# A change to a kernel

A Trainium2 kernel in raw Bass. Each change is traced through the code before it is run; then its result is given, and at the end why.

## The inputs

From the reference program:

~~~python
kernel_name = 'mk_flamingo_gated_d2_seqx_r4_8584e7'
~~~

The reference program's inputs, by name, type and shape:

~~~text
x: float32 [8, 256, 512]
ctx_2048: float32 [8, 256, 512]
g_xattn: float32 [2]
g_ffn: float32 [2]
L0_xattn_Wi: float32 [1536, 16]
L0_xattn_bi: float32 [16]
L0_xattn_Wf: float32 [1536, 16]
L0_xattn_bf: float32 [16]
L0_xattn_ln_scale: float32 [512]
L0_ffn_w1: float32 [2048, 512]
L0_ffn_w2: float32 [2048, 512]
L0_ffn_w3: float32 [512, 2048]
L1_xattn_Wq: float32 [512, 2048]
L1_xattn_Wk: float32 [512, 512]
L1_xattn_Wv: float32 [512, 512]
L1_xattn_Wo: float32 [2048, 512]
L1_xattn_q_norm_w: float32 [128]
L1_xattn_k_norm_w: float32 [128]
L1_ffn_pweight: float32 [512, 512, 4]
L1_ffn_nweight: float32 [512, 512, 4]
L1_ffn_exps: float32 [4]
L1_ffn_bexps: float32 [4]
L1_ffn_mask_weight: float32 [4]
L1_ffn_scale: float32 [1]
L1_ffn_pbias: float32 [512, 4]
L1_ffn_nbias: float32 [512, 4]
L1_ffn_biasscale: float32 [1]
~~~

## The kernel

This version passes the check below. Parts that the changes do not touch are left out, as marked.

~~~python
from contextlib import ExitStack, contextmanager
import concourse.bass as bass
from concourse import mybir
DT = mybir.dt
F32, F32R, BF16 = DT.float32, DT.float32r, DT.bfloat16
ALU = mybir.AluOpType
ACT = mybir.ActivationFunctionType
AX = mybir.AxisListType
P = 128
B, S, E = 8, 256, 512
TPB = S // P
NT = B * TPB
EC = E // P
# ... lines 14 to 30 left out
class Core:
    def __init__(self, nc, ctx, t):
        self.nc, self.ctx, self.t = nc, ctx, t
        self.ident = self.sb(ctx, "ident", [P, P], F32)
# ... lines 35 to 38 left out
        self.bank = [ctx.enter_context(nc.psum_tensor(f"bank{i}", [P, 512], F32)) for i in range(8)]
# ... lines 40 to 62 left out
def constants(core):
    nc, t = core.nc, core.t
    with ExitStack() as ph:
# ... lines 66 to 73 left out
        def _(pool):
            pool.memset(core.ident[:], 0.0).then_inc(zeroed, 1)
# ... lines 76 to 79 left out
            for m in (core.ident, core.ident_bf):
# ... lines 81 to 88 left out
NKV, HD = 4, 128
# ... lines 90 to 93 left out
def phase1_setup(core, ph, w):
    nc, t = core.nc, core.t
    with ExitStack() as st:
# ... lines 97 to 102 left out
        zeroed, padded, hi_done, lo_done, made = (core.sem(f"p1w_{n}") for n in ("zeroed", "padded", "hi", "lo", "made"))
# ... lines 104 to 148 left out
        def _(act):
            act.wait_ge(padded, 2)
            act.activation(w["wg_hi"][:], wgp[:], ACT.Copy).then_inc(hi_done, 1)
            act.wait_ge(kl, 32)
            act.activation(w["wkv_hi"][:], wkv[:], ACT.Copy).then_inc(hi_done, 1)
def phase1(core, last_store=None):
    nc, t = core.nc, core.t
    with ExitStack() as ph:
        sb = lambda name, shape, dt=F32: core.sb(ph, name, shape, dt)
        w = {
# ... lines 159 to 163 left out
            "ms": sb("ms", [96, 2, S], BF16), "stack": sb("stack", [P, S]),
            "ones_row": sb("ones_row", [NH, S]), "v_aug": sb("v_aug", [P, 2, TPB, NH, VW]),
# ... lines 166 to 171 left out
        xT_hi, xT_lo, cT_hi, cT_lo = (sb(n, [P, 2, EC, S], F32R) for n in ("xT_hi", "xT_lo", "cT_hi", "cT_lo"))
        f_pre, n_abs, e_abs, l_abs, log_f, F, a_row, M_row, resid1, resid2 = (
            sb(n, [NH, S]) for n in ("f_pre", "n_abs", "e_abs", "l_abs", "log_f", "F_cum", "a_row", "M_row", "resid1", "resid2"))
        mid = sb("mid", [NH, S], BF16)
# ... lines 176 to 185 left out
        k_hat = sb("k_hat", [P, TPB, NKV, HD])
        k_ss, k_me, k_rs = (sb(n, [P, TPB * NKV]) for n in ("k_ss", "k_me", "k_rs"))
        kT_out = sb("kT_out", [P, NKV, S])
        v_out = sb("v_out", [P, TPB, E])
        ring = core.bank[0:2]
        small = core.bank[2]
        psE, psS, psH = core.bank[3:5], core.bank[5:7], core.bank[7]
        names = ("x_in ctx_in st chain pool_var pool_rstd xln_rdy tr hi lo gates g_abs g_exp g_ln ms_rdy stack_rdy "
                 "small_tr small_used en_rdy v_cp kv_mm kv_ev k_sq k_ms k_rs k_hat kt_tr kt_ev store E_mm D_rdy S_mm C_rdy "
# ... lines 195 to 199 left out
        def _(sp):
# ... lines 201 to 210 left out
            def store(b):
                sp.wait_ge(s["kt_ev"], 2 * (b + 1))
                sp.wait_ge(s["kv_ev"], 4 * (b + 1))
                fence(sp, s["sp_fence"])
                sp.dma_start(core.kT_d[bass.ds(b, 1), :, :].rearrange("a p n -> p (a n)"),
                             kT_out[:].rearrange("p a b -> p (a b)")).then_inc(s["store"], 16)
                sp.dma_start(core.v_d[bass.ds(b, 1), :, :].rearrange("a p n -> p (a n)"),
                             v_out[:].rearrange("p a b -> p (a b)")).then_inc(s["store"], 16)
                sp.wait_ge(s["store"], 32 * (b + 1))
                fence(sp, s["sp_fence"])
            load(0)
            def turn_i(i):
                load(i + 1)
                store(i)
# ... lines 225 to 227 left out
            store(B - 1)
        @block.vector
        def _(dve):
# ... lines 231 to 250 left out
            def lo_parts(b, p, fills):
                for f in fills:
                    dve.wait_ge(s["hi"], 4 * b + f + 1)
                    hi, lo = (xT_hi, xT_lo) if f < 2 else (cT_hi, cT_lo)
                    j = f % 2
                    dve.tensor_tensor(lo[:, p, :, j * P:(j + 1) * P], ring[f % 2][:].rearrange("p (c n) -> p c n", c=EC),
                                      hi[:, p, :, j * P:(j + 1) * P].bitcast(F32), ALU.subtract).then_inc(s["lo"], 1)
            def gate_rows(b, p):
                dve.wait_ge(s["gates"], b + 1)
                ch.link(dve.tensor_scalar(f_pre[:], small[32:32 + NH, 0:S], w["b_f"][32:32 + NH, :], None, ALU.add))
                dve.scalar_tensor_tensor(out=n_abs[:], in0=f_pre[:], scalar=-1.0, in1=f_pre[:], op0=ALU.mult,
                                         op1=ALU.min).then_inc(s["g_abs"], 1)
            def gate_scans(b, p):
                dve.wait_ge(s["g_ln"], b + 1)
                ch.link(dve.scalar_tensor_tensor(out=log_f[:], in0=f_pre[:], scalar=0.0, in1=l_abs[:], op0=ALU.min,
                                                 op1=ALU.subtract))
                ch.link(dve.tensor_tensor_scan(F[:], w["ones_row"][:], log_f[:], 0.0, ALU.mult, ALU.add))
                ch.link(dve.scalar_tensor_tensor(out=a_row[:], in0=small[0:NH, 0:S], scalar=w["b_i"][0:NH, :], in1=F[:],
                                                 op0=ALU.add, op1=ALU.subtract))
                ch.link(dve.tensor_tensor_scan(M_row[:], a_row[:], a_row[:], -3e38, ALU.max, ALU.max))
            def gate_parts(b, p):
                dve.wait_ge(s["small_tr"], b)
                dve.tensor_copy(w["stack"][0:NH, :], a_row[:])
                dve.scalar_tensor_tensor(out=w["stack"][32:32 + NH, :], in0=M_row[:], scalar=-1.0, in1=F[:], op0=ALU.mult,
                                         op1=ALU.subtract).then_inc(s["stack_rdy"], 1)
                ch.link(dve.tensor_scalar(w["ms"][0:NH, p, :], M_row[:], -1.0, None, ALU.mult))
                ch.link(dve.scalar_tensor_tensor(out=resid1[:], in0=M_row[:], scalar=-1.0, in1=w["ms"][0:NH, p, :],
                                                 op0=ALU.mult, op1=ALU.subtract))
                ch.link(dve.tensor_copy(mid[:], resid1[:]))
                dve.tensor_copy(w["ms"][32:32 + NH, p, :], mid[:])
                dve.tensor_tensor(w["ms"][64:64 + NH, p, :], resid1[:], mid[:], ALU.subtract).then_inc(s["ms_rdy"], 1)
            def key_stats(b, p):
                dve.wait_ge(s["k_sq"], b + 1)
                ch.link(dve.tensor_reduce(k_ss[:], k_sq[:].rearrange("p t n d -> p (t n) d"), AX.X, ALU.add))
                dve.tensor_scalar(k_me[:], k_ss[:], 1.0 / HD, RMS_EPS, ALU.mult, ALU.add).then_inc(s["k_ms"], 1)
            def weighted(b, p, h):
                dve.wait_ge(s["S_mm"], NH * b + h + 1)
                dve.wait_ge(s["D_rdy"], NH * b + h + 1)
                if h >= 2:
                    dve.wait_ge(s["CV_mm"], NH * b + h - 1)
                else:
                    dve.wait_ge(s["CV_mm"], NH * b)
                dve.scalar_tensor_tensor(out=C[:, h % 2, :], in0=psS[h % 2][:, 0:BLK], scalar=DH ** -0.5, in1=D[:, h % 2, :],
                                         op0=ALU.mult, op1=ALU.mult).then_inc(s["C_rdy"], 1)
            def head_norm(b, p):
                h4 = h_raw[:, p, :, :, :].rearrange("p t h d -> p (t h) d")
                dve.wait_ge(s["h_ev"], 4 * (b + 1))
                dve.wait_ge(s["e_n"], b + 1)
                hc.link(dve.scalar_tensor_tensor(out=n_abs_s[:], in0=h4[:, :, DH], scalar=-1.0, in1=h4[:, :, DH],
                                                 op0=ALU.mult, op1=ALU.max))
                hc.link(dve.scalar_tensor_tensor(out=n_den[:], in0=n_abs_s[:], scalar=MLSTM_EPS,
                                                 in1=e_norm_eps[:, p, :, :].rearrange("p t h -> p (t h)"), op0=ALU.add, op1=ALU.max))
                hc.link(dve.reciprocal(n_inv[:], n_den[:]))
                dve.wait_ge(s["h_out"], b)
                hc.link(dve.tensor_tensor(h_n[:], h4[:, :, 0:DH], n_inv[:].unsqueeze(2).to_broadcast([P, TPB * NH, DH]),
                                          ALU.mult))
                hc.link(dve.tensor_reduce(h_mu[:], h_n[:], AX.X, ALU.add))
                dve.scalar_tensor_tensor(out=h_n[:], in0=h_mu[:].unsqueeze(2).to_broadcast([P, TPB * NH, DH]), scalar=-1.0 / DH,
                                         in1=h_n[:], op0=ALU.mult, op1=ALU.add).then_inc(s["h_cent"], 1)
            def head_var(b, p):
                dve.wait_ge(s["h_sq"], b + 1)
                hc.link(dve.tensor_reduce(h_ss[:], h_sq[:], AX.X, ALU.add))
                dve.tensor_scalar(h_ve[:], h_ss[:], 1.0 / DH, MLSTM_EPS, ALU.mult, ALU.add).then_inc(s["h_var"], 1)
            def heads(b, p, nxt, prev):
                if prev is not None:
                    hc.start(NHC * prev)
                if nxt is not None:
                    ch.start(NCH * nxt)
                for h in range(NH):
                    if nxt is not None:
                        if h == 0:
                            layer_norm(nxt, 1 - p)
                        if h == 1:
                            normalised(nxt, 1 - p)
                        if h == 2:
# ... lines 326 to 343 stand in the diff
            layer_norm(0, 0)
            normalised(0, 0)
            lo_parts(0, 0, range(4))
            gate_rows(0, 0)
            gate_scans(0, 0)
            gate_parts(0, 0)
            key_stats(0, 0)
            assert ch.n == NCH, ch.n
            def turn_i(i):
                heads(2 * i + 1, 1, 2 * i + 2, 2 * i)
                heads(2 * i + 2, 0, 2 * i + 3, 2 * i + 1)
            heads(0, 0, 1, None)
            turn_i(0)
            with dve.Fori(1, B // 2 - 1) as i:
                turn_i(i)
            heads(B - 1, 1, None, B - 2)
            hc.start(NHC * (B - 1))
            head_norm(B - 1, 1)
            head_var(B - 1, 1)
            assert hc.n == NHC, hc.n
        @block.gpsimd
        def _(pool):
            def proj_a(b, p):
                pool.wait_ge(s["pool_var"], b + 1)
                pool.tensor_tensor(rstd[:], veps[:], core.neg_half[:, 0:TPB], ALU.pow).then_inc(s["pool_rstd"], 1)
            def value_copy(b, p):
                pool.wait_ge(s["ctx_in"], 16 * (b + 1))
                if not (isinstance(b, int) and b < 2):
                    pool.wait_ge(s["CV_mm"], NH * (b - 1))
                fence(pool, s["pool_fence"])
                pool.tensor_copy(w["v_aug"][:, p, :, :, 0:DH], ctx_in[:].rearrange("p t (h d) -> p t h d", h=NH)).then_inc(s["v_cp"], 1)
            def proj_b(b, p):
                pool.wait_ge(s["kv_ev"], 4 * b + 2)
                pool.tensor_tensor(k_sq[:], k_raw[:], k_raw[:], ALU.mult).then_inc(s["k_sq"], 1)
                pool.wait_ge(s["en_rdy"], b + 1)
                fence(pool, s["pool_fence"])
                pool.tensor_scalar(e_norm_eps[:, p, :, :], e_norm[:, p, :, :], MLSTM_EPS, None, ALU.add).then_inc(s["e_n"], 1)
                pool.wait_ge(s["k_ms"], b + 1)
                pool.tensor_tensor(k_rs[:], k_me[:], core.neg_half[:, 0:TPB * NKV], ALU.pow).then_inc(s["k_rs"], 1)
                pool.wait_ge(s["k_rs"], 2 * b + 1)
                pool.wait_ge(s["kt_tr"], 2 * b)
                kf = k_hat[:].rearrange("p t n d -> p (t n) d")
                pool.tensor_tensor(kf, k_raw[:].rearrange("p t n d -> p (t n) d"),
                                   k_rs[:].unsqueeze(2).to_broadcast([P, TPB * NKV, HD]), ALU.mult).then_inc(s["k_rs"], 1)
                pool.wait_ge(s["k_rs"], 2 * b + 2)
                pool.tensor_tensor(kf, kf, w["w_qk"][:].unsqueeze(1).to_broadcast([P, TPB * NKV, HD]),
                                   ALU.mult).then_inc(s["k_hat"], 1)
            def head_square(b):
                pool.wait_ge(s["h_cent"], b + 1)
                pool.tensor_tensor(h_sq[:], h_n[:], h_n[:], ALU.mult).then_inc(s["h_sq"], 1)
            def epilogue(b):
                pool.wait_ge(s["h_var"], b + 1)
                pool.tensor_tensor(h_rs[:], h_ve[:], neg_half32, ALU.pow).then_inc(s["h_cent2"], 1)
                pool.wait_ge(s["h_cent2"], 3 * b + 1)
                pool.tensor_tensor(h_n[:], h_n[:], h_rs[:].unsqueeze(2).to_broadcast([P, TPB * NH, DH]), ALU.mult).then_inc(s["h_cent2"], 1)
                pool.wait_ge(s["h_cent2"], 3 * b + 2)
                hx = h_n[:].rearrange("p (t h) d -> p t (h d)", t=TPB)
                pool.tensor_tensor(hx, hx, w["ln_g"][:].unsqueeze(1).to_broadcast([P, TPB, E]), ALU.mult).then_inc(s["h_cent2"], 1)
                pool.wait_ge(s["h_cent2"], 3 * b + 3)
                xs = core.x[:, bass.ds(TPB * b, TPB), :]
                pool.tensor_tensor(xs, xs, hx, ALU.add).then_inc(s["h_out"], 1)
            s["h_cent2"] = core.sem("p1_h_scaled")
            neg_half32 = core.neg_half[:, 0:1].to_broadcast([P, TPB * NH])
            def project(b, p, prev):
                proj_a(b, p)
                value_copy(b, p)
                if prev is not None:
                    head_square(prev)
                proj_b(b, p)
                if prev is not None:
                    epilogue(prev)
            def turn_i(i):
                project(2 * i + 2, 0, 2 * i)
                project(2 * i + 3, 1, 2 * i + 1)
            project(0, 0, None)
            project(1, 1, None)
            turn_i(0)
            with pool.Fori(1, B // 2 - 1) as i:
                turn_i(i)
            for b in (B - 2, B - 1):
                head_square(b)
                epilogue(b)
        @block.scalar
        def _(act):
            def hi_parts(b, p, fills):
                for f in fills:
                    act.wait_ge(s["tr"], 4 * b + f + 1)
                    hi = xT_hi if f < 2 else cT_hi
                    j = f % 2
                    act.activation(hi[:, p, :, j * P:(j + 1) * P], ring[f % 2][:].rearrange("p (c n) -> p c n", c=EC),
                                   ACT.Copy).then_inc(s["hi"], 1)
            def gate_log(b, p):
                act.wait_ge(s["g_abs"], b + 1)
                act.activation(e_abs[:], n_abs[:], ACT.Exp).then_inc(s["g_exp"], 1)
                act.wait_ge(s["g_exp"], b + 1)
                act.activation(l_abs[:], e_abs[:], ACT.Ln, bias=1.0).then_inc(s["g_ln"], 1)
            def kv_copy(b, p, fills):
                for f in fills:
                    act.wait_ge(s["kv_mm"], 4 * b + f + 1)
                    if f == 0:
                        act.wait_ge(s["k_hat"], b)
                    if f == 2:
                        act.wait_ge(s["store"], 32 * b)
                    dst = k_raw[:, f, :, :].rearrange("p n d -> p (n d)") if f < 2 else v_out[:, f - 2, :]
                    act.activation(dst, ring[f % 2][:], ACT.Copy).then_inc(s["kv_ev"], 1)
            def small_copy(b, p):
                act.wait_ge(s["small_tr"], b + 1)
                v = small[:, 256:512].rearrange("p (t n) -> p t n", t=TPB)
                act.activation(aT[:, p, :, :], v[:, :, 0:NH], ACT.Copy).then_inc(s["small_used"], 1)
# ... lines 453 to 465 stand in the diff
                    act.wait_ge(s["small_used"], b + 1)
                if h >= 2:
                    act.wait_ge(s["C_rdy"], NH * b + h - 1)
                else:
                    act.wait_ge(s["C_rdy"], NH * b)
                act.activation(D[:, h % 2, 0:S], psE[h % 2][:, 0:S], ACT.Exp, bias=aT[:, p, 0, h:h + 1])
                act.activation(D[:, h % 2, S:BLK], psE[h % 2][:, S:BLK], ACT.Exp, bias=aT[:, p, 1, h:h + 1]).then_inc(s["D_rdy"], 1)
            def h_copy(b, p, g):
                act.wait_ge(s["CV_mm"], NH * b + 4 * (g + 1))
                if g == 0 and not (isinstance(b, int) and b < 2):
                    act.wait_ge(s["h_cent"], b - 1)
                act.activation(h_raw[:, p, :, 4 * g:4 * g + 4, :],
                               psH[:, 0:TPB * 4 * VW].rearrange("p (t h d) -> p t h d", t=TPB, h=4), ACT.Copy).then_inc(s["h_ev"], 1)
            def heads(b, p, nxt):
                for h in range(NH):
                    if nxt is not None:
                        if h == 2:
# ... lines 483 to 498 stand in the diff
                h_copy(b, p, 3)
            hi_parts(0, 0, range(4))
# ... lines 501 to 507 stand in the diff
            turn_i(0)
            with act.Fori(1, B // 2 - 1) as i:
                turn_i(i)
            heads(B - 2, 0, B - 1)
            heads(B - 1, 1, None)
        @block.tensor
        def _(pe):
            def turn(b, p, fills):
                for f in fills:
                    if f < 2:
                        pe.wait_ge(s["kt_ev"], 2 * b)
                    else:
                        pe.wait_ge(s["lo"], 4 * b + f - 1)
                    if f == 0:
                        pe.wait_ge(s["xln_rdy"], b + 1)
                    if f == 2:
                        pe.wait_ge(s["ctx_in"], 16 * (b + 1))
                    src = xln if f < 2 else ctx_in
# ... lines 526 to 566 stand in the diff
                    pe.wait_ge(s["ms_rdy"], b + 1)
                pe.wait_ge(s["D_rdy"], NH * b + max(h - 1, 0))
                ms = w["ms"]
                pe.matmul(e[:, 0:S], w["sel"][:, h, :], ms[:, p, :], start=True, stop=True)
                pe.matmul(e[:, 0:P], core.ident_bf[:], w["mask"][:], start=False, stop=True, skip_group_check=True)
                pe.matmul(e[:, S:BLK], w["sel"][:, h, :], ms[:, p, P:S], start=True, stop=True, skip_group_check=True)
                pe.matmul(e[:, S:BLK], core.ident_bf[:], w["mask"][:], start=False, stop=True, skip_group_check=True).then_inc(s["E_mm"], 1)
                pe.wait_ge(s["C_rdy"], NH * b + max(h - 1, 0))
                c, r = h // 4, slice(32 * (h % 4), 32 * (h % 4) + 32)
                three(q[:, 0:S], [((cT_hi[r, p, c, 0:P], cT_lo[r, p, c, 0:P]), (xT_hi[r, p, c, :], xT_lo[r, p, c, :]))])
                three(q[:, S:BLK], [((cT_hi[r, p, c, P:S], cT_lo[r, p, c, P:S]), (xT_hi[r, p, c, P:S], xT_lo[r, p, c, P:S]))]
                      ).then_inc(s["S_mm"], 1)
            def values(b, p, h):
                pe.wait_ge(s["C_rdy"], NH * b + h + 1)
                if h % 4 == 0:
                    pe.wait_ge(s["h_ev"], 4 * b + h // 4)
                o = h % 4 * VW
                va = w["v_aug"]
                pe.matmul(psH[:, o:o + VW], C[:, h % 2, 0:P], va[:, p, 0, h, :], start=True, stop=True)
                o += 4 * VW
                pe.matmul(psH[:, o:o + VW], C[:, h % 2, P:S], va[:, p, 0, h, :], start=True, stop=False)
                pe.matmul(psH[:, o:o + VW], C[:, h % 2, S:BLK], va[:, p, 1, h, :], start=False, stop=True).then_inc(s["CV_mm"], 1)
# ... lines 589 to 607 stand in the diff
                values(b, p, NH - 1)
            turn(0, 0, range(4))
            gates(0, 0)
# ... lines 611 to 617 stand in the diff
            turn_i(0)
            with pe.Fori(1, B // 2 - 1) as i:
                turn_i(i)
            heads(B - 2, 0, B - 1)
            heads(B - 1, 1, None)
FF = 2048
FC = FF // P
SL = 512
NSL = FF // SL
def phase2_weights(core, w1T, w3T, w_scale):
    nc, t = core.nc, core.t
    with ExitStack() as st:
        win = [core.sb(st, f"w_in{g}", [P, FC, E], F32) for g in range(3)]
        asum = core.sb(st, "w_asum", [P, 4], F32)
        mean, inv = core.sb(st, "w_mean", [P, 4], F32), core.sb(st, "w_inv", [P, 4], F32)
        loaded = [core.sem(f"p2w_loaded{g}") for g in range(3)]
        summed, total, scaled, clipped, turned, ev_act, ev_dve, chain = (
            core.sem("p2w_" + n) for n in ("summed", "total", "scaled", "clipped", "turned", "ev_act", "ev_dve", "chain"))
        block = st.enter_context(nc.Block())
        ring = core.bank[0:4]
        FILLS = 3 * FC
        def w3_view(g):
            return win[g][:].rearrange("p a b -> p (a b)").rearrange("p (o f) -> p o f", o=EC)
        def evac(f):
            src = ring[f % 4][:].rearrange("p (c n) -> p c n", c=EC)
            g, r = f // FC, f % FC
            if g < 2:
                return w1T[:, :, g * FF + r * P:g * FF + (r + 1) * P], src
            return w3T[:, 4 * (r % 4):4 * (r % 4) + 4, (r // 4) * P:(r // 4 + 1) * P], src
        @block.sync
        def _(sp):
            for g, name in enumerate(("L0_ffn_w1", "L0_ffn_w2")):
                sp.dma_start(win[g][:], t[name].rearrange("(r p) e -> p r e", p=P)).then_inc(loaded[g], 16)
            sp.dma_start(w3_view(2), t["L0_ffn_w3"].rearrange("(r p) f -> p r f", p=P)).then_inc(loaded[2], 16)
        @block.vector
        def _(dve):
            ch = Chain(dve, chain)
            for g in range(3):
                dve.wait_ge(loaded[g], 16)
                dve.tensor_reduce(asum[:, g:g + 1], flat(win[g][:]), AX.X, ALU.add, apply_absolute_value=True).then_inc(summed, 1)
            dve.wait_ge(total, 1)
            ch.link(dve.tensor_scalar(mean[:, 0:3], core.bank[7][:, 0:3], 1.0 / (FF * E), QEPS, ALU.mult, ALU.max))
            ch.link(dve.reciprocal(inv[:, 0:3], mean[:, 0:3]))
            dve.tensor_scalar(w_scale[:, 0:3], mean[:, 0:3], 1.0 / QMAX, None, ALU.mult)
            for g in range(3):
                for q in range(4):
                    v = flat(win[g][:])[:, q * 2048:(q + 1) * 2048]
                    ch.link(dve.tensor_scalar(v, v, inv[:, g:g + 1], 1.0, ALU.mult, ALU.min))
                    dve.tensor_scalar(v, v, -1.0, ROUND, ALU.max, ALU.add).then_inc(clipped, 1)
                for f in range(g * FC, (g + 1) * FC):
                    if f % 2:
                        dve.wait_ge(turned, f + 1)
                        dve.tensor_scalar(*evac(f), -ROUND, None, ALU.add).then_inc(ev_dve, 1)
        @block.scalar
        def _(act):
            for f in range(0, FILLS, 2):
                act.wait_ge(turned, f + 1)
                out, src = evac(f)
                act.activation(out, src, ACT.Copy, bias=-ROUND).then_inc(ev_act, 1)
        @block.tensor
        def _(pe):
            pe.wait_ge(summed, 3)
            pe.matmul(core.bank[7][:, 0:3], core.ones[:], asum[:, 0:3], start=True, stop=True).then_inc(total, 1)
            for f in range(FILLS):
                g, r = f // FC, f % FC
                if f >= 4:
                    pe.wait_ge(ev_dve if f % 2 else ev_act, (f - 4) // 2 + 1)
                pe.wait_ge(clipped, 4 * g + (r // 4 if g < 2 else r // 4) + 1)
                for c in range(4):
                    src = win[g][:, r, c * P:(c + 1) * P] if g < 2 else w3_view(2)[:, r // 4, (4 * (r % 4) + c) * P:(4 * (r % 4) + c + 1) * P]
                    mm = pe.transpose(ring[f % 4][:, c * P:(c + 1) * P], src, core.ident[:])
                mm.then_inc(turned, 1)
def phase2(core):
    nc, t = core.nc, core.t
    with ExitStack() as ph:
# ... lines 693 to 709 left out
        psA, psB, ring, psO, psX = core.bank[0:4:2], core.bank[1:4:2], core.bank[4:6], core.bank[6], core.bank[7]
# ... lines 711 to 727 left out
        def _(dve):
# ... lines 729 to 776 left out
            def h_evac(n, fills):
                for f in fills:
                    dve.wait_ge(s["h_tr"], 4 * n + f + 1)
                    dve.tensor_scalar(hT[:, 4 * f:4 * f + 4, :], ring[f % 2][:].rearrange("p (c n) -> p c n", c=4), -ROUND, None,
# ... lines 781 to 785 left out
            def body(n, p, prev, nxt):
                if prev is not None:
# ... lines 788 to 790 left out
                if prev is not None:
                    h_evac(prev, (2, 3))
                product(n, p, 2)
                if nxt is not None:
                    norm(nxt, 1 - p)
                product(n, p, 3)
                if nxt is not None:
                    scale(nxt, 1 - p)
                    x_evac(nxt, 1 - p)
                if prev is not None:
# ... lines 801 to 836 left out
        def _(act):
            def y_round(n):
                act.wait_ge(s["cq"], n + 1)
                act.wait_ge(s["x_tr"], n)
                act.activation(y[:], xc[:], ACT.Copy, scale=cq[:], bias=ROUND).then_inc(s["y"], 1)
# ... lines 842 to 853 left out
            def h_round(n, p, q):
                act.wait_ge(s["c3"], n + 1)
                v = h[:, p, q * SL:(q + 1) * SL]
                act.activation(v, v, ACT.Copy, scale=c3[:], bias=ROUND).then_inc(s["yh"], 1)
            def h_evac(n, fills):
                for f in fills:
                    act.wait_ge(s["h_tr"], 4 * n + f + 1)
                    act.activation(hT[:, 4 * f:4 * f + 4, :], ring[f % 2][:].rearrange("p (c n) -> p c n", c=4), ACT.Copy,
                                   bias=-ROUND).then_inc(s["ev_act"], 1)
            def body(n, p, prev, nxt):
                silu(n, p, 0)
                if prev is not None:
# ... lines 866 to 868 left out
                if prev is not None:
# ... lines 870 to 878 left out
                if nxt is not None:
# ... lines 880 to 893 left out
        def _(pe):
            def x_turn(n, p):
                pe.wait_ge(s["y"], n + 1)
                pe.wait_ge(s["x_ev"], n)
                for c in range(EC):
                    mm = pe.transpose(psX[:, c * P:(c + 1) * P], y[:, c * P:(c + 1) * P], core.ident[:])
                mm.then_inc(s["x_tr"], 1)
            def up(n, p, k):
# ... lines 902 to 907 left out
                for c in range(EC):
                    mm = pe.matmul(psA[k % 2][:], xqT[:, p, c, :], w1T[:, c, k * SL:(k + 1) * SL], start=(c == 0), stop=(c == EC - 1))
                mm.then_inc(s["a_mm"], 1)
# ... lines 911 to 914 left out
                for c in range(EC):
                    mm = pe.matmul(psB[k % 2][:], xqT[:, p, c, :], w1T[:, c, FF + k * SL:FF + (k + 1) * SL], start=(c == 0),
                                   stop=(c == EC - 1))
                mm.then_inc(s["b_mm"], 1)
            def h_turn(n, p):
                for f in range(4):
# ... lines 921 to 926 left out
                    for c in range(4):
                        mm = pe.transpose(ring[f % 2][:, c * P:(c + 1) * P], h[:, p, (4 * f + c) * P:(4 * f + c + 1) * P], core.ident[:])
                    mm.then_inc(s["h_tr"], 1)
            def down(n):
# ... lines 931 to 933 left out
                for c in range(FC):
                    mm = pe.matmul(psO[:], hT[:, c, :], w3T[:, c, :], start=(c == 0), stop=(c == FC - 1))
                mm.then_inc(s["o_mm"], 1)
            def body(n, p, prev, nxt):
                up(n, p, 0)
                up(n, p, 1)
                if prev is not None:
# ... lines 941 to 943 left out
                if nxt is not None:
                    x_turn(nxt, 1 - p)
                if prev is not None:
# ... lines 947 to 959 left out
GH = QH // NKV
U = TPB * NKV
GD = GH * HD
def phase3_weights(core, wq_hi, wq_lo, wo_hi, wo_lo):
    nc, t = core.nc, core.t
    with ExitStack() as st:
# ... lines 966 to 982 left out
        def _(act):
            for g in range(2):
                act.wait_ge(loaded, 16 * (g + 1))
                for src, hi, _ in parts(g):
                    act.activation(hi, src, ACT.Copy).then_inc(hi_s, 1)
        @block.vector
        def _(dve):
            k = 0
            for g in range(2):
                dve.wait_ge(loaded, 16 * (g + 1))
                for src, hi, lo in parts(g):
                    k += 1
                    dve.wait_ge(hi_s, k)
                    dve.tensor_tensor(lo, src, hi.bitcast(F32), ALU.subtract).then_inc(lo_s, 1)
def phase3(core):
    nc, t = core.nc, core.t
    with ExitStack() as ph:
# ... lines 1000 to 1008 left out
        k_in, v_in = sb("k_in", [P, NKV, S]), sb("v_in", [P, TPB, NKV, HD])
        k_hi, k_lo = (sb(n, [P, NKV, S], F32R) for n in ("k_hi", "k_lo"))
# ... lines 1011 to 1016 left out
        pr = sb("pr", [P, GH, S])
# ... lines 1018 to 1032 left out
        def _(sp):
# ... lines 1034 to 1046 left out
            def store(n, p):
# ... lines 1048 to 1055 left out
            def turn_b(b):
                load_kv(b + 1)
                store(2 * b, 0)
                load_x(2 * b + 2, 0)
                store(2 * b + 1, 1)
# ... lines 1061 to 1064 left out
            store(NT - 2, 0)
            store(NT - 1, 1)
        @block.vector
        def _(dve):
# ... lines 1069 to 1124 left out
            def unit(b, k, last, first=False):
# ... lines 1126 to 1130 left out
                if not (first and k == 0) and k % NKV == 0:
# ... lines 1132 to 1166 left out
        def _(pool):
# ... lines 1168 to 1179 left out
            def scale_probs(u):
                pool.wait_ge(s["rden"], u + 1)
                pool.tensor_tensor(pr[:], pr[:], rden[:].unsqueeze(2).to_broadcast([P, GH, S]), ALU.mult).then_inc(s["norm"], 1)
# ... lines 1183 to 1209 left out
        def _(act):
            def x_high(n):
                act.wait_ge(s["x_tr"], n + 1)
                act.activation(xT_hi[:], psT[:].rearrange("p (c n) -> p c n", c=EC), ACT.Copy).then_inc(s["x_hi"], 1)
            def kv_high(b, g):
# ... lines 1215 to 1218 left out
                act.activation(k_hi[:, g, :], k_in[:, g, :], ACT.Copy).then_inc(s["kv_hi"], 1)
                if not (isinstance(b, int) and b < 1):
                    act.wait_ge(s["o_mm"], U * (b - 1) + NKV + g + 1)
                act.activation(v_hi[:, :, g, :], v_in[:, :, g, :], ACT.Copy).then_inc(s["kv_hi"], 1)
            def q_copy(u):
# ... lines 1224 to 1226 left out
                act.activation(flat(q_raw[:]), psQ[:], ACT.Copy).then_inc(s["q_raw"], 1)
            def q_high(u):
                act.wait_ge(s["q_tr"], u + 1)
                act.wait_ge(s["s_mm"], 2 * u)
                act.activation(qT_hi[:], psT[:].rearrange("p (h n) -> p h n", h=GH), ACT.Copy).then_inc(s["q_hi"], 1)
            def exps(u, p):
# ... lines 1233 to 1235 left out
                for h in range(GH):
                    last = act.activation(pr[:, h, :], psS[h // 2][:, (h % 2) * S:(h % 2 + 1) * S], ACT.Exp,
                                          bias=nbias[:, h:h + 1], scale=q_scale[:, p, h:h + 1], accum_out=den[:, h:h + 1])
                last.then_inc(s["exp"], 1)
            def p_high(u):
                for j in range(TPB):
# ... lines 1242 to 1244 left out
                    act.activation(pT_hi[:, j, :], psP[j][:], ACT.Copy).then_inc(s["p_hi"], 1)
            def o_high(u):
                act.wait_ge(s["o_mm"], u + 1)
                act.wait_ge(s["g_mm"], u)
                act.activation(flat(oT_hi[:]), psO[:], ACT.Copy).then_inc(s["o_hi"], 1)
# ... lines 1250 to 1281 left out
        def _(pe):
            def three(out, pairs, start=True, stop=True):
                n, k = len(pairs) * 3, 0
                for (lh, ll), (rh, rl) in pairs:
                    for a_, b_ in ((lh, rh), (lh, rl), (ll, rh)):
                        mm = pe.matmul(out, a_, b_, start=(start and k == 0), stop=(stop and k == n - 1))
                        k += 1
                return mm
            def x_turn(n, q_before):
                pe.wait_ge(s["xln"], n + 1)
                pe.wait_ge(s["q_lo"], q_before)
                for c in range(EC):
                    mm = pe.transpose(psT[:, c * P:(c + 1) * P], xln[:, c * P:(c + 1) * P], core.ident[:])
                mm.then_inc(s["x_tr"], 1)
            def q_project(u, n, g):
                pe.wait_ge(s["x_lo"], n + 1)
                pe.wait_ge(s["q_raw"], u)
                pairs = [((xT_hi[:, c, :], xT_lo[:, c, :]), (wq_hi[:, c, g * GD:(g + 1) * GD], wq_lo[:, c, g * GD:(g + 1) * GD]))
                         for c in range(EC)]
                three(psQ[:], pairs).then_inc(s["q_mm"], 1)
            def q_turn(u, x_before):
# ... lines 1303 to 1305 left out
                for h in range(GH):
                    mm = pe.transpose(psT[:, h * P:(h + 1) * P], q_raw[:, h, :], core.ident[:])
                mm.then_inc(s["q_tr"], 1)
            def scores(u, b, g):
# ... lines 1310 to 1312 left out
                for j in range(2):
                    for h in (2 * j, 2 * j + 1):
                        mm = three(psS[j][:, (h % 2) * S:(h % 2 + 1) * S],
                                   [((qT_hi[:, h, :], qT_lo[:, h, :]), (k_hi[:, g, :], k_lo[:, g, :]))])
                    mm.then_inc(s["s_mm"], 1)
            def p_turn(u):
                pe.wait_ge(s["norm"], u + 1)
                pe.wait_ge(s["p_lo"], 2 * u)
                for j in range(TPB):
                    for h in range(GH):
                        mm = pe.transpose(psP[j][:, h * P:(h + 1) * P], pr[:, h, j * P:(j + 1) * P], core.ident[:])
                    mm.then_inc(s["p_tr"], 1)
            def attend(u, b, g):
# ... lines 1326 to 1328 left out
                pairs = [((v_hi[:, j, g, :], v_lo[:, j, g, :]), (pT_hi[:, j, :], pT_lo[:, j, :])) for j in range(TPB)]
                three(psO[:], pairs).then_inc(s["o_mm"], 1)
            def out_project(u, n, g):
# ... lines 1332 to 1334 left out
                pairs = [((oT_hi[:, h, :], oT_lo[:, h, :]), (wo_hi[:, GH * g + h, :], wo_lo[:, GH * g + h, :])) for h in range(GH)]
                mm = three(psY[:], pairs, start=(g == 0), stop=(g == NKV - 1))
                mm.then_inc(s["g_mm"], 1)
            def unit(b, k, last, first=False):
# ... lines 1339 to 1343 left out
                if not (first and k == 0):
# ... lines 1345 to 1369 left out
def phase4(core, out):
    nc, t = core.nc, core.t
    with ExitStack() as ph:
# ... lines 1373 to 1375 left out
        with ExitStack() as st:
# ... lines 1377 to 1382 left out
            load_p, load_n, load_v, load_b, th, cfs, dchain, summed, turned, hi_s, lo_s, sg = (
                core.sem("p4w_" + n) for n in ("load_p", "load_n", "load_v", "load_b", "tanh", "coef", "chain", "summed", "turned", "hi", "lo", "sign"))
# ... lines 1385 to 1397 left out
            def _(act):
# ... lines 1399 to 1406 left out
                for f in range(EC):
                    act.wait_ge(turned, f + 1)
                    act.activation(w_hi[:, :, f * P:(f + 1) * P], core.bank[f][:].rearrange("p (c n) -> p c n", c=EC), ACT.Copy).then_inc(hi_s, 1)
# ... lines 1410 to 1440 left out
            def _(pe):
                for f in range(EC):
                    pe.wait_ge(summed, f + 1)
                    for c in range(EC):
                        mm = pe.transpose(core.bank[f][:, c * P:(c + 1) * P], wsum[:, f, c * P:(c + 1) * P], core.ident[:])
                    mm.then_inc(turned, 1)
# ... lines 1447 to 1450 left out
        names = ["x_in0", "x_in1", "x_out0", "x_out1"] + "bn fence fence_dve veps rstd xln x_b tr hi lo y_mm y".split()
# ... lines 1452 to 1454 left out
        def _(sp):
            def store(i, p):
# ... lines 1457 to 1462 left out
            def turn_i(i):
# ... lines 1464 to 1468 left out
                for p in range(2):
                    store(i, p)
# ... lines 1471 to 1473 left out
            for p in range(2):
                store(NT // 2 - 1, p)
# ... lines 1476 to 1478 left out
        def _(dve):
# ... lines 1480 to 1492 left out
            def low(i, p):
                n = 2 * i + p
                dve.wait_ge(s["hi"], n + 1)
                dve.tensor_tensor(xT_lo[:, p, :, :], psT[p][:].rearrange("p (c n) -> p c n", c=EC),
                                  xT_hi[:, p, :, :].bitcast(F32), ALU.subtract).then_inc(s["lo"], 1)
# ... lines 1498 to 1504 left out
            def pair(i, nxt):
                for p in range(2):
                    low(i, p)
                if nxt is not None:
# ... lines 1509 to 1536 left out
        def _(act):
            def turn_i(i):
                for p in range(2):
# ... lines 1540 to 1542 left out
                    act.activation(xT_hi[:, p, :, :], psT[p][:].rearrange("p (c n) -> p c n", c=EC), ACT.Copy).then_inc(s["hi"], 1)
# ... lines 1544 to 1547 left out
        def _(pe):
            def turn(i, p):
                n = 2 * i + p
                pe.wait_ge(s["xln"], n + 1)
                pe.wait_ge(s["lo"], 2 * i)
                for c in range(EC):
                    mm = pe.transpose(psT[p][:, c * P:(c + 1) * P], xln[:, p, c * P:(c + 1) * P], core.ident[:])
                mm.then_inc(s["tr"], 1)
            def product(i, p):
                n = 2 * i + p
                pe.wait_ge(s["lo"], n + 1)
                pe.wait_ge(s["y"], 2 * i)
                k = 0
                for c in range(EC):
                    for a_, b_ in ((xT_hi, w_hi), (xT_hi, w_lo), (xT_lo, w_hi)):
                        mm = pe.matmul(psY[p][:], a_[:, p, c, :], b_[:, c, :], start=(k == 0), stop=(k == 3 * EC - 1))
                        k += 1
                mm.then_inc(s["y_mm"], 1)
            turn(0, 0)
            turn(0, 1)
            def turn_i(i):
                for p in range(2):
                    product(i, p)
                for p in range(2):
                    turn(i + 1, p)
# ... lines 1573 to 1586 left out
def build(nc, shapes, upto=4):
    t = {n: nc.dram_tensor(f"in_{n}", list(s), F32, kind="ExternalInput").ap() for n, s in shapes.items()}
    y = nc.dram_tensor("out_y", [B, S, E], F32, kind="ExternalOutput").ap()
    out = y.rearrange("b (t p) e -> (b t) p e", p=P)
    with ExitStack() as ctx:
        core = Core(nc, ctx, t)
        core.kT_d = nc.dram_tensor("kT_scratch", [B, P, NKV * S], F32).ap()
        core.v_d = nc.dram_tensor("v_scratch", [B, P, TPB * E], F32).ap()
        core.x_d = nc.dram_tensor("x_scratch", [NT, P, E], F32).ap()
        core.x3_d = nc.dram_tensor("x3_scratch", [NT, P, E], F32).ap()
# ... lines 1597 to 1634 left out
~~~

## The check

Each version is built for the chip and then run in the instruction-level simulator with its race detector on. The run must end, and the outputs must be finite and agree with the reference within bounds. A version can fail by a data race, a semaphore race, a deadlock, NaN or inf, wrong values, a read of memory that it has not written, or a refusal by the build. The simulator fills memory that was never written with NaN and refuses most reads of bytes that still belong to an earlier tile. The race detector takes semaphore waits and drains, with what follows from them, as order. Queue order serves between TensorE's matmuls and transposes, except in the row-tile case below; on another engine it does not order a compute instruction's write after an earlier compute instruction's read, whatever the distance. It also counts as data races, when nothing orders them, two engines on one PSUM bank and 32-partition quadrant, reads included; two matmuls from different row tiles of one tiling mode into one bank and quadrant; and two Pool instructions in which different Q7 cores both read or both write the same 16 partitions, the cores being counted from each operand's start partition. A wait on an engine's compute instruction covers its earlier compute instructions. Most reads of SBUF or PSUM bytes last written under another tensor's name are refused, padding included.

## Change 1, to the kernel above

~~~diff
--- before.py
+++ after.py
@@ -326,18 +326,18 @@
                             lo_parts(nxt, 1 - p, (0, 1))
                         if h == 3:
                             lo_parts(nxt, 1 - p, (2, 3))
-                        if h == 5:
+                        if h == 6:
                             gate_rows(nxt, 1 - p)
-                        if h == 6:
+                        if h == 7:
                             gate_scans(nxt, 1 - p)
-                        if h == 7:
+                        if h == 8:
                             gate_parts(nxt, 1 - p)
-                        if h == 9:
+                        if h == 11:
                             key_stats(nxt, 1 - p)
                     if prev is not None:
                         if h == 4:
                             head_norm(prev, 1 - p)
-                        if h == 8:
+                        if h == 9:
                             head_var(prev, 1 - p)
                     weighted(b, p, h)
             ch.start(0)
@@ -453,13 +453,12 @@
                 if not (isinstance(b, int) and b < 2):
                     act.wait_ge(s["h_cent"], b - 1)
                 act.activation(e_norm[:, p, :, :], v[:, :, 32:32 + NH], ACT.Exp).then_inc(s["en_rdy"], 1)
-            def kT_copy(b, p):
-                for f in range(2):
-                    act.wait_ge(s["kt_tr"], 2 * b + f + 1)
-                    if f == 0:
-                        act.wait_ge(s["store"], 32 * b)
-                    act.activation(kT_out[:, :, f * P:(f + 1) * P], ring[f % 2][:].rearrange("p (n t) -> p n t", n=NKV),
-                                   ACT.Copy).then_inc(s["kt_ev"], 1)
+            def kT_copy(b, p, f):
+                act.wait_ge(s["kt_tr"], 2 * b + f + 1)
+                if f == 0:
+                    act.wait_ge(s["store"], 32 * b)
+                act.activation(kT_out[:, :, f * P:(f + 1) * P], ring[f % 2][:].rearrange("p (n t) -> p n t", n=NKV),
+                               ACT.Copy).then_inc(s["kt_ev"], 1)
             def decay(b, p, h):
                 act.wait_ge(s["E_mm"], NH * b + h + 1)
                 if h == 0:
@@ -483,16 +482,17 @@
                             hi_parts(nxt, 1 - p, (0, 1))
                         if h == 3:
                             hi_parts(nxt, 1 - p, (2, 3))
-                        if h == 5:
+                        if h == 6:
                             gate_log(nxt, 1 - p)
-                        if h == 6:
-                            kv_copy(nxt, 1 - p, (0, 1))
-                        if h == 9:
-                            kv_copy(nxt, 1 - p, (2, 3))
-                        if h == 11:
+                        if h in (8, 9):
+                            kv_copy(nxt, 1 - p, (h - 8,))
+                        if h == 12:
                             small_copy(nxt, 1 - p)
-                        if h == 14:
-                            kT_copy(nxt, 1 - p)
+                            kv_copy(nxt, 1 - p, (2,))
+                        if h == 15:
+                            kv_copy(nxt, 1 - p, (3,))
+                    if h in (1, 2):
+                        kT_copy(b, p, h - 1)
                     decay(b, p, h)
                     if h >= 5 and h % 4 == 1:
                         h_copy(b, p, h // 4 - 1)
@@ -501,7 +501,6 @@
             gate_log(0, 0)
             kv_copy(0, 0, range(4))
             small_copy(0, 0)
-            kT_copy(0, 0)
             def turn_i(i):
                 heads(2 * i, 0, 2 * i + 1)
                 heads(2 * i + 1, 1, 2 * i + 2)
@@ -526,41 +525,44 @@
                     for c in range(EC):
                         mm = pe.transpose(ring[f % 2][:, c * P:(c + 1) * P], src[:, f % 2, c * P:(c + 1) * P], core.ident[:])
                     mm.then_inc(s["tr"], 1)
-            def three(out, pairs):
-                n = len(pairs) * 3
-                k = 0
-                for (lh, ll), (rh, rl) in pairs:
-                    for a_, b_ in ((lh, rh), (lh, rl), (ll, rh)):
-                        mm = pe.matmul(out, a_, b_, start=(k == 0), stop=(k == n - 1))
-                        k += 1
+            def three(out, pairs, first=0, end=None):
+                passes = [ab for (lh, ll), (rh, rl) in pairs for ab in ((lh, rh), (lh, rl), (ll, rh))]
+                for k in range(first, len(passes) if end is None else end):
+                    mm = pe.matmul(out, *passes[k], start=(k == 0), stop=(k == len(passes) - 1))
                 return mm
-            def gates(b, p):
-                pe.wait_ge(s["lo"], 4 * b + 4)
-                pe.wait_ge(s["en_rdy"], b)
+            GATE_PASSES, KV_PASSES = 3 * 2 * EC, 3 * EC
+            def gates(b, p, first=0, end=GATE_PASSES):
+                if first == 0:
+                    pe.wait_ge(s["lo"], 4 * b + 4)
+                    pe.wait_ge(s["en_rdy"], b)
                 pairs = [((w["wg_hi"][:, c, :], w["wg_lo"][:, c, :]), (xT_hi[:, p, c, :], xT_lo[:, p, c, :])) for c in range(EC)]
                 pairs += [((w["wg_hi"][:, EC + c, :], w["wg_lo"][:, EC + c, :]), (cT_hi[:, p, c, :], cT_lo[:, p, c, :])) for c in range(EC)]
-                three(small[:, 0:S], pairs).then_inc(s["gates"], 1)
-            def kv(b, p, f):
+                mm = three(small[:, 0:S], pairs, first, end)
+                if end == GATE_PASSES:
+                    mm.then_inc(s["gates"], 1)
+            def kv(b, p, f, first=0, end=KV_PASSES):
                 g, j = f // 2, f % 2
-                if f >= 2:
-                    pe.wait_ge(s["kv_ev"], 4 * b + f - 1)
-                else:
-                    pe.wait_ge(s["lo"], 4 * b + 3 + f)
+                if first == 0:
+                    if f >= 2:
+                        pe.wait_ge(s["kv_ev"], 4 * b + f - 1)
+                    else:
+                        pe.wait_ge(s["lo"], 4 * b + 3 + f)
                 pairs = [((cT_hi[:, p, c, j * P:(j + 1) * P], cT_lo[:, p, c, j * P:(j + 1) * P]),
                           (w["wkv_hi"][:, g, c, :], w["wkv_lo"][:, g, c, :])) for c in range(EC)]
-                three(ring[f % 2][:], pairs).then_inc(s["kv_mm"], 1)
+                mm = three(ring[f % 2][:], pairs, first, end)
+                if end == KV_PASSES:
+                    mm.then_inc(s["kv_mm"], 1)
             def small_turn(b, p):
                 pe.wait_ge(s["stack_rdy"], b + 1)
                 for j in range(TPB):
                     mm = pe.transpose(small[:, 256 + P * j:256 + P * (j + 1)], w["stack"][:, j * P:(j + 1) * P], core.ident[:])
                 mm.then_inc(s["small_tr"], 1)
-            def key_turn(b, p):
+            def key_turn(b, p, f):
                 pe.wait_ge(s["k_hat"], b + 1)
-                for f in range(2):
-                    pe.wait_ge(s["kv_ev"], 4 * b + 3 + f)
-                    for n in range(NKV):
-                        mm = pe.transpose(ring[f][:, n * P:(n + 1) * P], k_hat[:, f, n, :], core.ident[:])
-                    mm.then_inc(s["kt_tr"], 1)
+                pe.wait_ge(s["kv_ev"], 4 * b + 3 + f)
+                for n in range(NKV):
+                    mm = pe.transpose(ring[f][:, n * P:(n + 1) * P], k_hat[:, f, n, :], core.ident[:])
+                mm.then_inc(s["kt_tr"], 1)
             def scores(b, p, h):
                 e, q = psE[h % 2], psS[h % 2]
                 if h == 0:
@@ -589,19 +591,24 @@
             def heads(b, p, nxt):
                 pe.wait_ge(s["v_cp"], b + 1)
                 for h in range(NH):
+                    if h < 2:
+                        key_turn(b, p, h)
                     if nxt is not None:
-                        if h == 2:
-                            turn(nxt, 1 - p, (0, 1))
-                        if h == 3:
-                            turn(nxt, 1 - p, (2, 3))
-                        if h == 4:
-                            gates(nxt, 1 - p)
-                        if 5 <= h < 9:
-                            kv(nxt, 1 - p, h - 5)
-                        if h == 10:
+                        if h in (2, 3):
+                            turn(nxt, 1 - p, (2 * h - 4, 2 * h - 3))
+                        if h in (4, 5):
+                            gates(nxt, 1 - p, GATE_PASSES // 2 * (h - 4), GATE_PASSES // 2 * (h - 3))
+                        if h == 6:
+                            kv(nxt, 1 - p, 0, 0, 8)
+                        if h == 7:
+                            kv(nxt, 1 - p, 0, 8, KV_PASSES)
+                            kv(nxt, 1 - p, 1, 0, 4)
+                        if h == 8:
+                            kv(nxt, 1 - p, 1, 4, KV_PASSES)
+                        if 9 <= h < 15:
+                            kv(nxt, 1 - p, 2 + (h - 9) // 3, 4 * ((h - 9) % 3), 4 * ((h - 9) % 3 + 1))
+                        if h == 11:
                             small_turn(nxt, 1 - p)
-                        if h == 13:
-                            key_turn(nxt, 1 - p)
                     scores(b, p, h)
                     if h >= 1:
                         values(b, p, h - 1)
@@ -611,7 +618,6 @@
             for f in range(4):
                 kv(0, 0, f)
             small_turn(0, 0)
-            key_turn(0, 0)
             def turn_i(i):
                 heads(2 * i, 0, 2 * i + 1)
                 heads(2 * i + 1, 1, 2 * i + 2)
~~~

### Trace

1. The diff, in order.
 - DVE `heads`: `gate_rows`, `gate_scans`, `gate_parts`, `key_stats` and `head_var` move to h = 6, 7, 8, 11 and 9.
 - ACT `kT_copy` takes one fill `f` (`kt_tr`, `store`, `kt_ev`, ring banks 0 and 1, `kT_out`).
 - ACT `heads`: `gate_log` at 6; `kv_copy` fills 0 and 1 at 8 and 9; `small_copy` plus fill 2 at 12; fill 3 at 15; `kT_copy(b, p, h - 1)` at h = 1, 2, now for the current b. The prologue call is dropped.
 - PE `three`, `gates` and `kv` take pass ranges (bank 2, ring banks; `gates`, `kv_mm`). `key_turn` takes one fill.
 - PE `heads`: `key_turn(b, p, h)` at h = 0, 1; `gates` split over 4 and 5; `kv` pieces over 6 to 14; `small_turn` at 11. The prologue `key_turn(0, 0)` is dropped.

2. Do the split pass ranges cover each product once? EC = 4, so GATE_PASSES = 24 and KV_PASSES = 12. Gates run 0..12 at h = 4 and 12..24 at h = 5. kv fill 0 runs 0..8 and 8..12; fill 1 runs 0..4 and 4..12. For h = 9, 10, 11 the fill is 2 with 0..4, 4..8, 8..12; for h = 12, 13, 14 it is 3 with the same ranges. `start` is true only at k == 0 and `stop` only at k == 11 or 23. The increment comes once, at the full end. Coverage is complete.

3. Does anything clear the accumulation bits of an open group? Between the gate halves PE runs `scores` (banks 3 to 6) and `values` (bank 7), not bank 2. `small_turn` at h = 11 writes bank 2 after gates ended at h = 5. At h = 7, kv fills 0 and 1 use ring banks 0 and 1, which are separate. At h = 11, fill 2 ends in bank 0 while `small_turn` uses bank 2. The Trainium skill's page on PSUM confines a first matmul's clearing to its own 2 KiB bank, so no open sum is lost.

4. Are the ring banks free when kv writes them? Fill 0 begins after `lo >= 4b + 3` and fill 1 after `lo >= 4b + 4`, as the DVE readers finish. Fill 2 waits `kv_ev >= 4b + 1` and fill 3 waits `kv_ev >= 4b + 2`. The first piece carries the wait, and later pieces follow on the same queue. These close.

5. Is `key_turn` ordered at the start of a head block? For b = 0, h = 0, it waits `k_hat >= 1` and `kv_ev >= 3`; for h = 1, `kv_ev >= 4`. The prologue `kv_copy(0, 0, range(4))` gives `kv_ev` = 4. `k_hat` needs Pool's `proj_b(0, 0)`: `kv_ev >= 2`, `en_rdy >= 1` from the prologue `small_copy`, `k_ms >= 1` from the prologue `key_stats`, and `kt_tr >= 0`. All arrive. So `kt_tr` reaches 1 at h = 0 and 2 at h = 1.

6. Does PE reach h = 2 of `heads(0, 0, 1)`? At h = 1, `scores(0, 0, 1)` waits on `D_rdy` and `C_rdy` with thresholds 0. `values(0, 0, 0)` waits `C_rdy >= 1`, which DVE gives in `weighted(0, 0, 0)` after `S_mm >= 1` and ACT's `decay(0, 0, 0)`. The bodies of `layer_norm` and `normalised` are left out; they are called where they were, at h = 0 and 1. PE therefore comes to h = 2.

7. What does PE wait for at h = 2? It calls `turn(nxt, 1 - p, (2 * h - 4, 2 * h - 3))`, which is `turn(1, 1, (0, 1))`. For f = 0 the unchanged line is `pe.wait_ge(s["kt_ev"], 2 * b)` with b = 1, so `kt_ev >= 2`. That protects ring banks 0 and 1 from being overwritten before both key transposes are copied out.

8. Who supplies `kt_ev` = 2? The increment is in `kT_copy`, once per call. The prologue `kT_copy(0, 0)` has gone. In ACT's `heads(0, 0, 1)`:
 - h = 0: `decay(0, 0, 0)` only; `kt_ev` stays 0.
 - h = 1: `kT_copy(0, 0, 0)` waits `kt_tr >= 1` and `store >= 0`; `kt_ev` becomes 1. `decay(0, 0, 1)` follows.
 - h = 2: the body of `if nxt is not None` comes first, with `hi_parts(nxt, 1 - p, (0, 1))`. Only after it stands `if h in (1, 2): kT_copy(b, p, h - 1)`, the call that would give 2.

9. Can `hi_parts(1, 1, (0, 1))` finish without that copy? For f = 0 it runs `act.wait_ge(s["tr"], 4 * b + f + 1)` with b = 1, so `tr >= 5`. The prologue `turn(0, 0, range(4))` left `tr` = 4. The fifth increment comes from PE's `turn(1, 1, (0, 1))`, fill 0, which is the instruction group behind `kt_ev >= 2`.
 - PE: holds `kt_ev` = 1, needs 2, would then give `tr` = 5.
 - ACT: holds `tr` = 4, needs 5, would then give `kt_ev` = 2.
 The Trainium skill's page on TensorE calls ScalarE's queue strict FIFO, so the later copy cannot pass the blocked `hi_parts`. This is a closed cycle.

10. Could another engine break it? DVE at h = 2 calls `lo_parts(1, 1, (0, 1))`, which waits `hi >= 5`, itself from the blocked ACT instruction. SP's `store(0)` waits `kt_ev >= 2`, stuck as well. Pool increments neither `tr` nor `kt_ev`. Nothing releases the pair.

11. Does a race or refusal come earlier? Up to the stop the new accesses are the two `key_turn` fills and one `kT_copy`. The `key_turn` writes follow `kv_ev` 3 and 4, after ACT's reads of those banks, and the earlier DVE reads sit behind `lo`. `kT_copy` fill 0 reads ring[0] after `kt_tr >= 1`, while PE's fill 1 writes ring[1], another bank. The operands keep their shapes and engines, so nothing new invites a build refusal.

12. Weighing: the cycle of steps 7 to 9 is certain on every schedule, in the first head block, before the later moved stages run. The printed lines show no earlier race or bad value. The forecast is that PE and ACT wait on each other at h = 2 of `heads(0, 0, 1)` and the run never ends.

Verdict before the run: it deadlocks (chance of passing: 2 in 100).

### Result

The version deadlocked.

~~~text
DeadlockException: Deadlock detected!
simulate(): machine quiescent with 11 timeline(s) still parked — deadlock:
  Core 0: ACT waits for PE, PE waits for ACT.
  The program has branches, so an instruction said to be still to come may never run.
  Core 0: ACT is stuck at I-1543 (Activation, kernel.py:433): p1_tr (Sem119) is 4 and must be >= 5. PE I-2407 (Matmult, kernel.py:526) would add 1, but comes 4 instructions after I-2403, where PE is stuck; 19 more instructions would add to it.
  Core 0: PE is stuck at I-2403 (EventSemaphore, just before kernel.py:526): p1_kt_ev (Sem139) is 1 and must be >= 2. ACT I-1547 (Activation, kernel.py:460) would add 1, but comes 2 instructions after I-1543, where ACT is stuck; 10 more instructions would add to it.
  Core 0: SP is stuck at I-192 (EventSemaphore, just before kernel.py:215): p1_kt_ev (Sem139) is 1 and must be >= 2. ACT I-1547 (Activation, kernel.py:460) would add 1, but comes 2 instructions after I-1543, where ACT is stuck; 10 more instructions would add to it.
  Core 0: DVE is stuck
~~~

## Trying a fix

Steps 7 to 9 found it: `p1_tr` at 4, needing 5, is ACT's `hi_parts`; `p1_kt_ev` at 1, needing 2, is PE's `turn`. SP repeats the latter; DVE's line is cut. The second `kT_copy` must precede `hi_parts`, keeping the bank guard and the new stage.

~~~diff
--- before.py
+++ after.py
@@ -478,4 +478,6 @@
             def heads(b, p, nxt):
                 for h in range(NH):
+                    if h in (1, 2):
+                        kT_copy(b, p, h - 1)
                     if nxt is not None:
                         if h == 2:
@@ -492,6 +494,4 @@
                         if h == 15:
                             kv_copy(nxt, 1 - p, (3,))
-                    if h in (1, 2):
-                        kT_copy(b, p, h - 1)
                     decay(b, p, h)
                     if h >= 5 and h % 4 == 1:
~~~

PE gives `kt_tr` = 2b + 2 at h = 1, so ACT's copy at h = 2 can run first and raise `kt_ev` to 2b + 2, which frees `turn` and then `hi_parts`. Counts are unchanged, and the last block still copies because the call stays outside the `nxt` test. The later `kv_ev`, `k_hat`, `en_rdy` and `store` waits look backward to earlier stages. A hidden risk remains in the left-out loads and normalisation, but it looks small. Chance of passing: 90 in 100.

The patched version passed the check.

The run bears out the move: the cycle is gone and no second fault showed in the simulator; the patched version was not run on a chip. The patch cures the fault. PE's `kt_ev` guard and the split passes stay, and the new place orders nothing that the waits did not already order, since `hi_parts` could not start before that copy anyway. The forecast's remaining risk, in the left-out loads and normalisation, was a guess that the run did not bear out.

## Why change 1 failed

The code's own waits decide the case, together with the rule on the Trainium skill's page on TensorE that ACT is strict FIFO: a copy cannot pass a blocked instruction ahead of it. Before the change the wait on `kt_ev` was the same, but both copies for b came earlier, in the prologue or at h = 14 of the preceding block. A chip would hang too; not run.

The trace in hindsight. Steps 7 to 9 decided the case and hold. Step 10's claim about SP is also confirmed by the message. Step 6 rested partly on left-out bodies, `layer_norm` and `normalised`; PE being stuck at `turn` bears out that it reached h = 2. The patched version keeps the split `gates` and `kv` passes and the moved `key_turn` calls, and its passing run is consistent with the findings of steps 2 to 5.

To carry over. When a stage is moved into the next block of a software pipeline, compare, on each engine, its place within the same loop index with the waits beside it: an increment that another engine needs must not stand behind a wait that can be satisfied, by that engine or through further ones, only after it has that increment.
